# A change to a kernel

A Trainium2 kernel in raw Bass. Each change is traced through the code before it is run; then its result is given, and at the end why.

## The inputs

From the reference program:

~~~python
kernel_name = 'mk_adaln_attn_ffn_d1_seqx_r8_04c0f9'
~~~

The reference program's inputs, by name, type and shape:

~~~text
x: float32 [8, 128, 128]
itok_B_0_63: int32 [8]
condB_zX: float32 [8]
condB_zY: float32 [8]
condB_zR: float32 [8]
L0_cond_W: float32 [64, 128, 128]
L0_cond_b: float32 [64, 128]
L0_attn_Wq: float32 [128, 128]
L0_attn_bq: float32 [128]
L0_attn_Wk: float32 [128, 128]
L0_attn_bk: float32 [128]
L0_attn_Wv: float32 [128, 128]
L0_attn_bv: float32 [128]
L0_attn_Wo: float32 [128, 128]
L0_attn_bo: float32 [128]
L0_attn_Wq_lsr: float32 [16, 8, 32]
L0_attn_Wk_lsr: float32 [16, 8, 32]
L0_ffn_Wg: float32 [128, 8]
L0_ffn_W1: float32 [8, 128, 256]
L0_ffn_W2: float32 [8, 128, 256]
L0_ffn_W3: float32 [8, 256, 128]
~~~

## The kernel

This version passes the check below. Parts that the changes do not touch are left out, as marked.

~~~python
import concourse.bass as bass
from concourse import mybir
from contextlib import ExitStack
def adaln_attention_reaction_moe(
    nc: bass.Bass,
    x: bass.AP,
    category: bass.AP,
    coef_x: bass.AP,
    coef_y: bass.AP,
    coef_r: bass.AP,
    cond_w: bass.AP,
    cond_b: bass.AP,
    wq: bass.AP,
    bq: bass.AP,
    wk: bass.AP,
    bk: bass.AP,
    wv: bass.AP,
    bv: bass.AP,
    wo: bass.AP,
    bo: bass.AP,
    wq_lsr: bass.AP,
    wk_lsr: bass.AP,
# ... lines 23 to 27 left out
):
# ... lines 29 to 33 left out
    ALU = mybir.AluOpType
    ACT = mybir.ActivationFunctionType
    AX = mybir.AxisListType.X
    B, T, D = x.shape
    CATS = cond_w.shape[0]
    H, DH, RANK = wq_lsr.shape
    E, _, HID = w1.shape
    PAIRS = B // 2
    HALF = B // 2
    QR = 4
    QC = H // QR
    STEPS = 2 * B
    TOPK = 2
    SCALE = float(RANK) ** -0.5
    MASKED = -1e30
    REGION = B * T + 2 * T
    FIRST = 8
    MORE = 9
    TILES = FIRST + E + MORE
    ROWS = E * REGION + (MORE + 1) * T
    PARTS = 16
    PART = ROWS // PARTS
    BLANK_P = 120
    LINES = TOPK * B * T
    NOWHERE = 1 << 20
    PAY = D + 2
    GROUP = 4
    SIZES = [1, 1, 2, 4, 2, 4, 2, 3, 3, 3]
    GROUPS = len(SIZES)
    UNIT = [(0, 2), (2, 2), (4, 2), (6, 1), (7, 1)]
# ... lines 64 to 66 left out
    with ctx:
        def sb(name, shape, dt=F32):
            return ctx.enter_context(nc.sbuf_tensor(name, shape, dt))
        def pb(name, n=512):
            return ctx.enter_context(nc.psum_tensor(name, [128, n], F32))
        def sem(name):
            return ctx.enter_context(nc.semaphore(name))
# ... lines 74 to 124 left out
        w12_lo = sb("w12_lo", [D, E, 2 * HID], F32R)
        coef = sb("coef", [T, 2, B])
        xT = sb("xT", [D, B, T])
        hT = sb("hT", [D, B, T])
# ... lines 129 to 142 left out
        yT = sb("yT", [128, 2, T])
        x1 = sb("x1", [T, B, D + 2])
        side_sum = sb("side_sum", [T, 2, D])
        react = sb("react", [T, 2, D])
# ... lines 147 to 197 left out
        sorted_du = nc.dram_tensor("sorted_du", [ROWS, PAY], F32).ap()
        blank_rows = nc.dram_tensor("blank_rows", [PART, PAY], F32).ap()
        y_lines = nc.dram_tensor("y_lines", [LINES, D], F32).ap()
# ... lines 201 to 240 left out
        wk_mm = sem("wk_mm")
        wk_cp = sem("wk_cp")
        cols_cp = sem("cols_cp")
        cast_done = sem("cast_done")
        onehot_done = sem("onehot_done")
        cb_mm = sem("cb_mm")
        cb_cp = sem("cb_cp")
        coef_done = sem("coef_done")
        hi_done = sem("hi_done")
        lo_done = sem("lo_done")
        xbo_done = sem("xbo_done")
        xT_mm = sem("xT_mm")
        xT_cp = [sem("xT_cp0"), sem("xT_cp1")]
        hT_mm = sem("hT_mm")
        hT_cp = sem("hT_cp")
        q_mm = sem("q_mm")
        q_cp = sem("q_cp")
        k_mm = sem("k_mm")
        k_low = sem("k_low")
        k_high = sem("k_high")
        v_mm = sem("v_mm")
        v_cp = sem("v_cp")
        bv_mm = sem("bv_mm")
        bias_done = sem("bias_done")
        s_done = sem("s_done")
        max_done = sem("max_done")
        exp_done = sem("exp_done")
        pT_done = sem("pT_done")
        pT_cp = [sem("pT_cp0"), sem("pT_cp1")]
        av_done = sem("av_done")
        inv_done = sem("inv_done")
        inv_spread = sem("inv_spread")
        invT_mm = sem("invT_mm")
        pair_cp = sem("pair_cp")
        yT_cp = sem("yT_cp")
        o_done = sem("o_done")
        x1_done = sem("x1_done")
        x1_edges = sem("x1_edges")
        lap_done = sem("lap_done")
        side_done = sem("side_done")
        react_done = sem("react_done")
        rx_done = sem("rx_done")
        dup_done = sem("dup_done")
        du_done = sem("du_done")
        duT_mm = sem("duT_mm")
        lg_mm = sem("lg_mm")
        lg_cp = sem("lg_cp")
        top_done = sem("top_done")
        index_done = sem("index_done")
        index_f = sem("index_f")
        chosen_done = sem("chosen_done")
        gap_done = sem("gap_done")
        gap_tanh = sem("gap_tanh")
        pay_du = sem("pay_du")
        pay_gate = sem("pay_gate")
        pos_mm = sem("pos_mm")
        place_mul = sem("place_mul")
        place_sum = sem("place_sum")
        placed = sem("placed")
        count_cp = sem("count_cp")
        base_done = sem("base_done")
        table_step = sem("table_step")
        experts_known = sem("experts_known")
        rows_known = sem("rows_known")
        du_out = [sem("du_out0"), sem("du_out1")]
        x_in = [sem(f"x_in{g}") for g in range(GROUPS)]
        x_tr = sem("x_tr")
        x_hi = sem("x_hi")
        x_lo = sem("x_lo")
        uv_done = sem("uv_done")
        tanh_done = sem("tanh_done")
        silu_done = sem("silu_done")
        hid_done = sem("hid_done")
        turned = sem("turned")
        turn_cp = sem("turn_cp")
        y_done = sem("y_done")
        y_cp = sem("y_cp")
# ... lines 318 to 322 left out
        def s_bank(n, i):
            return ps_s[n % 2][:, 512 * i:512 * i + 512]
        def uv_bank(t):
            return ps_s[(t + 1) % 2][:, 0:512]
        x_bank = ps_s[0][:, 512:1024]
        def turned_x_bank(g):
            return ps_t[:, 256:384] if g == 1 else x_bank
        def turn_bank(t):
            return (ps_s[1][:, 512:768], ps_t[:, 0:256])[t % 2]
        y_bank = ps_t[:, 512:640]
        def tail_bank(u):
            return (ps_u, ps_u, ps_u, ps_s[0], ps_m)[u]
        def choice_bank(p):
            return ps_m if p == PAIRS - 1 else ps_u
        def inv_bank(u):
            return ps_s[1][:, 768:896] if u == 4 else ps_t[:, 512:512 + T * UNIT[u][1]]
        def inverse_step(u):
            return (5, 9, 13, 15)[u]
        def invT_copied(u):
            return (1, 3, 5, 6, 8)[u]
        def duT_copied(p):
            return (2, 4, 7, 9)[p]
        def units_of(p):
            return (1, 2, 3, 5)[p]
        def second_half_by_act(n):
            return n % 2 == 0 and n >= 6
        def first_tile(g):
            return sum(SIZES[:g])
        def group_of(t):
            return max(g for g in range(GROUPS) if first_tile(g) <= t)
        SECOND = group_of(FIRST)
        def turn_after(g):
            return first_tile(g) - 2
        def batches(u):
            return slice(UNIT[u][0], UNIT[u][0] + UNIT[u][1])
        def slots_of(u):
            return slice(UNIT[u][0] % 2, UNIT[u][0] % 2 + UNIT[u][1])
        def terms(u):
            if u < 3:
                return [part[:, slots_of(u), :] for part in (side_sum, react, react_x, du_part)]
            return [hT[:, 2 * i:2 * i + 2, :][:, slots_of(u), :] for i in range(4)]
        def y_tile(t):
            return xT[:, B - 1, :] if t == TILES - 1 else ring[:, t, :]
        def load_line(queue, p):
            queue.wait_ge(y_out[0], 16 * (FIRST + E))
            if p >= PAIRS // 2:
                queue.wait_ge(y_out[1], 16 * MORE)
                queue.wait_ge(res_done, p - 1)
            queue.dma_start(line[:, 2 * (p % 2):2 * (p % 2) + 2, :, :].rearrange("t b k d -> t b (k d)"),
                            y_lines[2 * TOPK * T * p:2 * TOPK * T * (p + 1), :]
                            .rearrange("(b t k) d -> t b (k d)", b=2, k=TOPK)).then_inc(line_in[p], 16)
        def store(queue, p):
            queue.wait_ge(res_done, p + 1)
            queue.dma_start(out[2 * p:2 * p + 2].rearrange("b t d -> t b d"), result[:, 2 * p:2 * p + 2, :])\
                 .then_inc(out_done, 16)
        def x_tile(t):
            return x_tiles[:, t, :]
        block = ctx.enter_context(nc.Block())
        @block.sync
        def _(sp):
            def gather_weights(batches):
                for b in batches:
                    cat = sp.value_load(cat_row[0:1, b:b + 1], min_val=0, max_val=CATS - 1)
                    sp.dma_start(cond_w_sb[:, b, :], cond_w[bass.ds(cat, 1), :, :].rearrange("a d h -> (a d) h"))\
                      .then_inc(in_cond_w[b], 16)
            def tile_rows(first, n):
                return [sp.value_load(row_tab[0:1, t:t + 1], min_val=0, max_val=ROWS - T)
                        for t in range(first, first + n)]
            def load_tile(t, row):
                sp.dma_start(x_tile(t), sorted_du[bass.ds(row, T), :]).then_inc(x_in[group_of(t)], 16)
# ... lines 393 to 430 left out
        def _(pool):
# ... lines 432 to 467 left out
            def second_difference():
                pool.memset(stencil[:, :], 0.0).then_inc(c_stencil, 1)
                for n, (first, size, base, value) in enumerate(
                        [(0, T, 0, -2.0), (0, T, 1, 1.0), (0, T, -1, 1.0), (0, 1, -1, 2.0), (T - 1, 1, 2 - T, 2.0)]):
                    pool.wait_ge(c_stencil, n + 1)
                    cells = stencil[:, first:first + size]
                    pool.affine_select(out=cells, in_=cells, compare_op=ALU.not_equal, fill=value,
                                       base=base, pattern=[[-1, size]], channel_multiplier=1).then_inc(c_stencil, 1)
            def empty_rows():
                pool.memset(blank, 0.0).then_inc(c_fill, 1)
                pool.wait_ge(c_fill, 1)
                pool.iota(blank[:, :, D:D + 1].bitcast(I32).rearrange("p j a -> p (j a)"), pattern=[[0, PART // BLANK_P]],
                          base=NOWHERE, channel_multiplier=0).then_inc(c_fill, 1)
# ... lines 481 to 506 left out
            def add_output_bias(half):
                pool.wait_ge(in_x[half], 16)
                part = slice(HALF * half, HALF * half + HALF)
                pool.tensor_tensor(xbo_all[:, part, :], x_nat[:, part, :],
                                   bo_rows[:, :].rearrange("t (a d) -> t a d", a=1).to_broadcast([T, HALF, D]),
                                   ALU.add).then_inc(xbo_done, 1)
            def round_w12(q):
                if q == 0:
                    pool.wait_ge(in_w12[0], 16)
                    pool.wait_ge(in_w12[1], 16)
                for e in (2 * q, 2 * q + 1):
                    for i in range(2):
                        last = pool.tensor_copy(w12_hi[:, e, HID * i:HID * i + HID], w12_nat[:, e, i, :])
                last.then_inc(hi_done, 1)
            def rest_of_w12(e):
                pool.wait_ge(hi_done, e // 2 + 1)
                for i in range(2):
                    last = pool.tensor_tensor(w12_lo[:, e, HID * i:HID * i + HID], w12_nat[:, e, i, :],
                                              w12_hi[:, e, HID * i:HID * i + HID].bitcast(F32), ALU.subtract)
                last.then_inc(lo_done, 1)
            def split_w12(q):
                round_w12(q)
                rest_of_w12(2 * q)
                rest_of_w12(2 * q + 1)
            def late_slots():
                pool.wait_ge(k_low, 2)
                for i in range(QC):
                    last = pool.tensor_scalar(k_slot[:, HALF:B, i, :], k_raw[:, :, :], slot_rows[:, i:i + 1], None, ALU.mult)
                last.then_inc(k_high, 1)
            def channel_terms(u):
                here = batches(u)
                sides, reacts, reacts_x, _ = terms(u)
                pool.wait_ge(x1_done, u + 1)
                pool.tensor_copy(x1[:, here, 0:D + 2:D + 1], x1[:, here, 2:D:D - 3]).then_inc(x1_edges, 1)
                if u in (1, 2):
                    pool.wait_ge(du_done, u)
                for i, b in enumerate(range(here.start, here.stop)):
                    last = pool.tensor_scalar(reacts[:, i, :], x1[:, b, 1:D + 1], coef[:, 0, b:b + 1],
                                              coef[:, 1, b:b + 1], ALU.mult, ALU.add)
                last.then_inc(react_done, 1)
                pool.wait_ge(x1_edges, u + 1)
                pool.tensor_tensor(sides, x1[:, here, 0:D], x1[:, here, 2:D + 2], ALU.add).then_inc(side_done, 1)
                pool.wait_ge(react_done, u + 1)
                pool.tensor_tensor(reacts_x, reacts, x1[:, here, 1:D + 1], ALU.mult).then_inc(rx_done, 1)
            def repeat_du(u):
                pool.wait_ge(du_done, u + 1)
                pool.tensor_copy(pay[:, batches(u), 1, 0:D], pay[:, batches(u), 0, 0:D]).then_inc(pay_du, 1)
            def carry_gates(p):
                pool.wait_ge(gap_tanh, p + 1)
                for k, sign in enumerate((0.25, -0.25)):
                    last = pool.tensor_scalar(pay[:, 2 * p:2 * p + 2, k, D + 1:D + 2],
                                              gap_t[:, :].rearrange("t (b a) -> t b a", a=1),
                                              sign, 0.25, ALU.mult, ALU.add)
                last.then_inc(pay_gate, 1)
            def send_tokens(p):
                pool.wait_ge(placed, p + 1)
                pool.wait_ge(pay_du, units_of(p))
                pool.wait_ge(pay_gate, p + 1)
                for b in range(2):
                    for k in range(TOPK):
                        pool.indirect_dma_start(
                            out=sorted_du, out_offset=bass.IndirectOffsetOnAxis(
                                ap=place_i[:, p, 2 * b + k:2 * b + k + 1], axis=0),
                            in_=pay[:, 2 * p + b, k, :], in_offset=None).then_inc(du_out[p // 2], 16)
            def return_tile(t):
                pool.wait_ge(y_cp, t + 1)
                pool.indirect_dma_start(
                    out=y_lines, out_offset=bass.IndirectOffsetOnAxis(
                        ap=x_tile(t)[:, D:D + 1].bitcast(I32), axis=0),
                    in_=y_tile(t), in_offset=None, bounds_check=LINES - 1, oob_is_err=False).then_inc(y_out[0 if t < FIRST + E else 1], 16)
            second_difference()
            empty_rows()
            routing_constants()
            pool.wait_ge(bias_done, 1)
            add_output_bias(0)
            split_w12(0)
            late_slots()
            split_w12(1)
            round_w12(2)
            channel_terms(0)
            add_output_bias(1)
            repeat_du(0)
            rest_of_w12(4)
            carry_gates(0)
            rest_of_w12(5)
            split_w12(3)
            channel_terms(1)
            pool.wait_ge(fill_out, 16)
            pool.wait_ge(c_lines, TOPK)
            send_tokens(0)
            repeat_du(1)
            carry_gates(1)
            send_tokens(1)
            channel_terms(2)
            channel_terms(3)
            channel_terms(4)
            carry_gates(2)
            send_tokens(2)
            carry_gates(3)
            send_tokens(3)
            for t in range(TILES):
                return_tile(t)
        @block.scalar
        def _(act):
            for i, w in enumerate((wq_lsr, wk_lsr)):
                act.dma_start(lsr_nat[:, i, :], w.rearrange("h d r -> (h d) r")).then_inc(in_lsr, 16)
            act.dma_start(wk_nat[:, :], wk).then_inc(in_wk, 16)
            act.dma_start(proj_w[:, 0, :], wq).then_inc(in_proj, 16)
            act.dma_start(proj_w[:, 1, :], wv).then_inc(in_proj, 16)
            act.wait_ge(in_cat, 16)
            for b in range(2, HALF):
                cat = act.value_load(cat_row[0:1, b:b + 1], min_val=0, max_val=CATS - 1)
                act.dma_start(cond_w_sb[:, b, :], cond_w[bass.ds(cat, 1), :, :].rearrange("a d h -> (a d) h"))\
                   .then_inc(in_cond_w[b], 16)
            def copy_q(half):
                bank = ps_u[:, :] if half else ps_s[0][:, 512:1024]
                act.wait_ge(q_mm, half + 1)
                nc.scalar.activation(qT[:, HALF * half:HALF * half + HALF, :],
                                     bank.rearrange("h (b t) -> h b t", b=HALF), ACT.Identity,
                                     bias=bq_slot[:, 0:1]).then_inc(q_cp, 1)
            def slots():
                act.wait_ge(k_mm, 2)
                for i in range(QC):
                    last = nc.scalar.activation(k_slot[:, 2:HALF, i, :], ps_t[:, 0:256].rearrange("h (b t) -> h b t", t=T),
                                                ACT.Identity, bias=bk_slot[:, i:i + 1], scale=slot_rows[:, i:i + 1])
                last.then_inc(k_high, 1)
            def spread_inverses(b):
                act.wait_ge(inv_done, b + 1)
                if b >= 2:
                    act.wait_ge(invT_mm, b // 2)
                nc.scalar.activation(inv_rep[:, b % 2, :].rearrange("i (h d) -> i h d", d=DH),
                                     inv_sum[:, b, :].rearrange("i (h a) -> i h a", a=1).to_broadcast([T, H, DH]), ACT.Copy)\
                    .then_inc(inv_spread, 1)
            def copy_probsT_half(n, i):
                act.wait_ge(pT_done, 2 * n + 1 + i)
                act.wait_ge(av_done, n - 1)
                nc.scalar.activation(probsT[:, n % 2, QC * i:QC * i + QC, :],
                                     ps_t[:, 512 * i:512 * i + 512].rearrange("j (c i) -> j c i", c=QC), ACT.Copy)\
                    .then_inc(pT_cp[i], 1)
            def first_residual(u):
                act.wait_ge(o_done, u + 1)
                nc.scalar.activation(x1[:, batches(u), 1:D + 1], tail_bank(u)[:, 0:T].rearrange("t (b d) -> t b d", b=1),
                                     ACT.Copy).then_inc(x1_done, 1)
            def repeat_du(u):
                act.wait_ge(du_done, u + 1)
                nc.scalar.activation(pay[:, batches(u), 1, 0:D], pay[:, batches(u), 0, 0:D], ACT.Copy).then_inc(pay_du, 1)
            def copy_v():
                act.wait_ge(v_mm, 1)
                act.wait_ge(c_zero, 1)
                nc.scalar.activation(
                    v_pad[:, 0:HALF * QC, :].rearrange("j n (r x) -> j n r x", x=32 + DH)[:, :, :, 0:DH],
                    ps_s[1][:, 0:512].rearrange("j (n r d) -> j n r d", r=QR, d=DH), ACT.Copy).then_inc(v_cp, 1)
            def exps(n, first, end):
                b, z = n // 2, n % 2
                for i in range(first, end):
                    if i % QC == 0:
                        act.wait_ge(max_done, 2 * n + i // QC + 1)
                    if i == 0 and n >= 3:
                        act.wait_ge(pT_done, 2 * (n - 2))
                    h = QC * (i % QC) + 2 * z + i // QC
                    last = nc.scalar.activation(probs[:, n % 3, i, :], ps_s[z][:, T * i:T * i + T], ACT.Exp,
                                                bias=neg_max[:, z, i:i + 1], accum_out=row_sum[:, b, h:h + 1])
                if end == 2 * QC:
                    last.then_inc(exp_done, 1)
            def copy_invT(u):
                act.wait_ge(invT_mm, u + 1)
                if u:
                    act.wait_ge(yT_cp, min(u, 3))
                nc.scalar.activation(invT[:, slots_of(u), :], inv_bank(u).rearrange("h (b i) -> h b i", i=T), ACT.Copy)\
                    .then_inc(pair_cp, 1)
            def copy_duT(p):
                act.wait_ge(duT_mm, p + 1)
                nc.scalar.activation(duT, choice_bank(p)[:, 0:256].rearrange("d (b s) -> d b s", b=2), ACT.Copy)\
                    .then_inc(pair_cp, 1)
            def tanh_gap(p):
                act.wait_ge(gap_done, p + 1)
                if p:
                    act.wait_ge(pay_gate, p)
                nc.scalar.activation(gap_t[:, :], gap[:, :], ACT.Tanh, scale=0.5).then_inc(gap_tanh, 1)
            def round_x(g):
                act.wait_ge(x_tr, g + 1)
                if g >= 2:
                    act.wait_ge(uv_done, first_tile(g - 1))
                n = SIZES[g]
                nc.scalar.activation(duT_hi[:, g % 2, 0:n, :],
                                     turned_x_bank(g)[:, 0:T * n].rearrange("d (n s) -> d n s", n=n),
                                     ACT.Copy).then_inc(x_hi, 1)
            def tanh_tile(t):
                act.wait_ge(uv_done, t + 1)
                if t >= 2:
                    act.wait_ge(silu_done, t - 1)
                nc.scalar.activation(tanh_u[:, t % 2, :], uv_bank(t)[:, 0:HID], ACT.Tanh, scale=0.5)\
                    .then_inc(tanh_done, 1)
            def copy_turned(t):
                act.wait_ge(turned, t + 1)
                if t >= 2:
                    act.wait_ge(y_done, t - 1)
                nc.scalar.activation(hiddenT[:, t % 2, :, :], turn_bank(t).rearrange("h (c s) -> h c s", c=2), ACT.Copy)\
                    .then_inc(turn_cp, 1)
            def weigh_tile(t):
                act.wait_ge(y_done, t + 1)
                nc.scalar.activation(y_tile(t), y_bank, ACT.Copy, scale=x_tile(t)[:, D + 1:D + 2])\
                    .then_inc(y_cp, 1)
            act.dma_start(proj_w[:, 2, :], wo).then_inc(in_wo, 16)
            act.wait_ge(c_id, 2)
            nc.scalar.activation(ident_b[:, :], ident[:, :], ACT.Copy).then_inc(c_id, 1)
            act.wait_ge(xT_mm, 2)
            nc.scalar.activation(xT[:, HALF:B, :], ps_s[0][:, 512:1024].rearrange("d (b t) -> d b t", b=HALF), ACT.Copy)\
                .then_inc(xT_cp[1], 1)
            act.wait_ge(cols_cp, 2)
            act.wait_ge(c_slots, 1)
            copy_q(0)
            slots()
            copy_v()
            for n in range(STEPS):
                if n == 1:
                    copy_q(1)
                if n % 4 == 0 and n >= 8:
                    copy_duT((n - 8) // 4)
                if n % 4 == 1 and n >= 9:
                    tanh_gap((n - 9) // 4)
                if n % 4 == 1 and n >= 5:
                    copy_invT((n - 5) // 4)
                if n == STEPS - 1:
                    copy_invT(3)
                exps(n, 0, QC)
                if n % 4 == 3 and n < STEPS - 1:
                    spread_inverses((n - 3) // 2)
                if n == STEPS - 2:
                    spread_inverses(B - 2)
                if n % 4 == 0 and n >= 4:
                    spread_inverses((n - 4) // 2 + 1)
                if n >= 2 and second_half_by_act(n - 2):
                    copy_probsT_half(n - 2, 1)
                exps(n, QC, 2 * QC)
            copy_probsT_half(STEPS - 2, 1)
            copy_duT(2)
            copy_probsT_half(STEPS - 1, 0)
            spread_inverses(B - 1)
            first_residual(3)
            copy_invT(4)
            repeat_du(2)
            tanh_gap(2)
            round_x(0)
            first_residual(4)
            round_x(1)
            repeat_du(3)
            tanh_tile(0)
            copy_duT(3)
            round_x(2)
            for t in range(1, TILES + 2):
                if t == 2:
                    tanh_gap(3)
                if t < TILES and t != FIRST:
                    tanh_tile(t)
                if t == 1:
                    repeat_du(4)
                if t >= 2:
                    weigh_tile(t - 2)
                if t - 1 < TILES:
                    copy_turned(t - 1)
                if t == FIRST:
                    round_x(SECOND)
                    tanh_tile(t)
                for g in range(3, GROUPS):
                    if g != SECOND and t == turn_after(g):
                        round_x(g)
            load_line(act, 3)
            store(act, 3)
        @block.vector
        def _(dve):
            def row_max(n, i):
                dve.wait_ge(s_done, n + 1)
                nc.vector.tensor_reduce(neg_max[:, n % 2, QC * i:QC * i + QC],
                                        s_bank(n, i).rearrange("i (c j) -> i c j", c=QC), AX, ALU.max, negate=True)\
                    .then_inc(max_done, 1)
            def copy_probsT_half(n, i):
                dve.wait_ge(pT_done, 2 * n + 1 + i)
                if n >= 2:
                    dve.wait_ge(av_done, n - 1)
                nc.vector.tensor_copy(probsT[:, n % 2, QC * i:QC * i + QC, :],
                                      ps_t[:, 512 * i:512 * i + 512].rearrange("j (c i) -> j c i", c=QC)).then_inc(pT_cp[i], 1)
            def slots():
                dve.wait_ge(k_mm, 1)
                for i in range(QC):
                    last = nc.vector.tensor_scalar(k_slot[:, 0:2, i, :], ps_s[0][:, 0:256].rearrange("h (b t) -> h b t", t=T),
                                                   bk_fold[:, 0:1], slot_rows[:, i:i + 1], ALU.add, ALU.mult)
                last.then_inc(k_low, 1)
            def late_keys():
                dve.wait_ge(k_mm, 3)
                nc.vector.tensor_scalar(k_raw[:, :, :], ps_u[:, :].rearrange("h (b t) -> h b t", t=T), bk_fold[:, 0:1],
                                        None, ALU.add).then_inc(k_low, 1)
            def bias_h(half):
                bank = ps_u[:, :] if half else ps_s[1][:, 512:1024]
                dve.wait_ge(hT_mm, half + 1)
                part = slice(HALF * half, HALF * half + HALF)
                nc.vector.tensor_tensor(hT[:, part, :], bank.rearrange("d (b t) -> d b t", b=HALF),
                                        cond_bias[:, part].rearrange("d (b a) -> d b a", a=1)
                                        .to_broadcast([D, HALF, T]), ALU.add).then_inc(hT_cp, 1)
            def late_values():
                dve.wait_ge(v_mm, 2)
                nc.vector.tensor_copy(
                    v_pad[:, HALF * QC:2 * HALF * QC, :].rearrange("j n (r x) -> j n r x", x=32 + DH)[:, :, :, 0:DH],
                    ps_u[:, :].rearrange("j (n r d) -> j n r d", r=QR, d=DH)).then_inc(v_cp, 1)
            def invert_sums(b):
                dve.wait_ge(exp_done, 2 * b + 2)
                nc.vector.reciprocal(inv_sum[:, b, :], row_sum[:, b, :]).then_inc(inv_done, 1)
            def norm_y(u):
                here = slots_of(u)
                dve.wait_ge(av_done, 2 * batches(u).stop)
                dve.wait_ge(pair_cp, invT_copied(u))
                if u:
                    dve.wait_ge(o_done, min(u, 3))
                nc.vector.tensor_tensor(yT[:, here, :],
                                        ps_m[:, T * here.start:T * here.stop].rearrange("h (b i) -> h b i", i=T),
                                        invT[:, here, :], ALU.mult).then_inc(yT_cp, 1)
            def first_residual(u):
                here, n = batches(u), UNIT[u][1]
                dve.wait_ge(o_done, u + 1)
                dve.wait_ge(xbo_done, here.start // HALF + 1)
                nc.vector.tensor_tensor(x1[:, here, 1:D + 1], tail_bank(u)[:, 0:T * n].rearrange("t (b d) -> t b d", b=n),
                                        xbo_all[:, here, :], ALU.add).then_inc(x1_done, 1)
            def diffuse_along(u):
                sides, _, reacts_x, parts = terms(u)
                dve.wait_ge(side_done, u + 1)
                dve.wait_ge(rx_done, u + 1)
                for i, b in enumerate(range(batches(u).start, batches(u).stop)):
                    last = nc.vector.scalar_tensor_tensor(parts[:, i, :], sides[:, i, :], coef_rows[:, 0, b:b + 1],
                                                          reacts_x[:, i, :], ALU.mult, ALU.add)
                last.then_inc(dup_done, 1)
            def diffuse(u):
                parts = terms(u)[3]
                dve.wait_ge(lap_done, u + 1)
                dve.wait_ge(dup_done, u + 1)
                for i, b in enumerate(range(batches(u).start, batches(u).stop)):
                    last = nc.vector.scalar_tensor_tensor(pay[:, b, 0, 0:D], tail_bank(u)[:, D * i:D * i + D],
                                                          coef_rows[:, 1, b:b + 1], parts[:, i, :], ALU.mult, ALU.add)
                last.then_inc(du_done, 1)
            def rank_experts(p):
                dve.wait_ge(lg_mm, p + 1)
                nc.vector.tensor_copy(logits[:, :, :], choice_bank(p)[:, 0:2 * E].rearrange("t (b e) -> t b e", b=2))
                for b in range(2):
                    last = nc.vector.max(top8[:, b, :], choice_bank(p)[:, E * b:E * b + E])
                last.then_inc(top_done, 1)
                dve.wait_ge(top_done, p + 1)
                if p:
                    dve.wait_ge(gap_tanh, p)
                nc.vector.tensor_tensor(gap[:, :].rearrange("t (b a) -> t b a", a=1), top8[:, :, 0:1],
                                        top8[:, :, 1:2], ALU.subtract).then_inc(gap_done, 1)
                for b in range(2):
                    last = nc.vector.max_index(top_i[:, b, :], top8[:, b, :], logits[:, b, :])
                last.then_inc(index_done, 1)
                dve.wait_ge(index_done, p + 1)
                nc.vector.tensor_copy(top_f[:, :, :], top_i[:, :, 0:2]).then_inc(index_f, 1)
                dve.wait_ge(index_f, p + 1)
                nc.vector.tensor_tensor(chosen_b[:, p, :, :], expert_f[:, :, :],
                                        top_f[:, :, :].rearrange("t b (k a) -> t (b k) a", a=1)
                                        .to_broadcast([T, 4, E]), ALU.is_equal).then_inc(chosen_done, 1)
            def find_places(p):
                dve.wait_ge(pos_mm, p + 1)
                if p % 2:
                    nc.vector.tensor_reduce(count[:, p // 2, :],
                                            choice_bank(p)[0:1, 4 * E:12 * E].rearrange("a (m e) -> a e m", e=E),
                                            AX, ALU.add).then_inc(count_cp, 1)
                nc.vector.tensor_tensor(place[:, :, :], choice_bank(p)[:, 0:4 * E].rearrange("t (m e) -> t m e", e=E),
                                        chosen_b[:, p, :, :], ALU.mult).then_inc(place_mul, 1)
                dve.wait_ge(place_mul, p + 1)
                nc.vector.tensor_reduce(place_f[:, :], place[:, :, :], AX, ALU.add).then_inc(place_sum, 1)
                dve.wait_ge(place_sum, p + 1)
                nc.vector.tensor_copy(place_i[:, p, :], place_f[:, :]).then_inc(placed, 1)
            def rate_tiles():
                dve.wait_ge(count_cp, 1)
                dve.wait_ge(c_route_f, 5)
                nc.vector.scalar_tensor_tensor(over[:, :, :], count[:, 0:1, :].to_broadcast([1, HALF, E]), 32.0,
                                               off_f[:, :, :], ALU.mult, ALU.subtract).then_inc(table_step, 1)
                nc.vector.tensor_tensor(behind[:, :], base_f[:, 0, :], count[:, 0, :], ALU.add).then_inc(table_step, 1)
                dve.wait_ge(table_step, 1)
                nc.vector.scalar_tensor_tensor(rated[:, :, :], over[:, :, :], 32.0 * T, order_f[:, :, :],
                                               ALU.min, ALU.subtract).then_inc(table_step, 1)
            def choose_tiles():
                dve.wait_ge(table_step, 3)
                nc.vector.max(best[:, :], rated[:, :, :].rearrange("a i e -> a (i e)")).then_inc(table_step, 1)
                dve.wait_ge(table_step, 4)
                nc.vector.max_index(best_i[:, :], best[:, :], rated[:, :, :].rearrange("a i e -> a (i e)"))\
                    .then_inc(table_step, 1)
            def tabulate_first():
                dve.wait_ge(table_step, 5)
                nc.vector.tensor_copy(best_f[:, :], best_i[:, :]).then_inc(table_step, 1)
                nc.vector.tensor_scalar(expert_tab[:, 0:FIRST], best_i[:, :].bitcast(I32), E - 1, None, ALU.bitwise_and)\
                    .then_inc(experts_known, 1)
                dve.wait_ge(experts_known, 1)
                nc.vector.tensor_scalar(far[:, :], expert_tab[:, 0:FIRST], float(REGION - T // E), None, ALU.mult)\
                    .then_inc(table_step, 1)
                dve.wait_ge(table_step, 7)
                nc.vector.scalar_tensor_tensor(row_tab[:, 0:FIRST], best_f[:, :], float(T // E), far[:, :],
                                               ALU.mult, ALU.add).then_inc(rows_known, 1)
            def count_first():
                nc.vector.tensor_scalar(taken[:, :, :], rated[:, :, :], best[:, FIRST - 1:FIRST], None, ALU.is_ge)\
                    .then_inc(table_step, 1)
                dve.wait_ge(table_step, 8)
                nc.vector.tensor_reduce(n_taken[:, :], taken[:, :, :].rearrange("a i e -> a e i"), AX, ALU.add)\
                    .then_inc(table_step, 1)
            def what_first_leave():
                dve.wait_ge(table_step, 9)
                nc.vector.scalar_tensor_tensor(front[:, 0:E], n_taken[:, :], float(T), base_f[:, 0, :], ALU.mult, ALU.add)\
                    .then_inc(table_step, 1)
                dve.wait_ge(table_step, 10)
                nc.vector.tensor_tensor(base_f[:, 1, :], behind[:, :], front[:, 0:E], ALU.max).then_inc(base_done, 1)
            def tabulate_second():
                nc.vector.tensor_copy(row_tab[:, FIRST:FIRST + E], front[:, 0:E]).then_inc(rows_known, 1)
            def what_is_apart():
                dve.wait_ge(base_done, 1)
                nc.vector.tensor_tensor(left[:, :], base_f[:, 1, :], front[:, 0:E], ALU.subtract).then_inc(table_step, 1)
                nc.vector.tensor_tensor(apart[:, :], front[:, 1:E + 1], front[:, 0:E], ALU.subtract).then_inc(table_step, 1)
                nc.vector.tensor_scalar(step_on[:, E:E + 1], front[:, 0:1], float(T), None, ALU.add).then_inc(table_step, 1)
            def count_more():
                dve.wait_ge(count_cp, 2)
                dve.wait_ge(table_step, 13)
                nc.vector.tensor_tensor(rest[:, :], left[:, :], count[:, 1, :], ALU.add).then_inc(table_step, 1)
                dve.wait_ge(table_step, 14)
                nc.vector.tensor_tensor(full[:, :, :], starts_f[:, :, :],
                                        rest[:, :].rearrange("a (e i) -> a e i", i=1).to_broadcast([1, E, B - 1]),
                                        ALU.is_lt).then_inc(table_step, 1)
                dve.wait_ge(table_step, 15)
                nc.vector.tensor_reduce(n_tiles[:, :], full[:, :, :], AX, ALU.add).then_inc(table_step, 1)
                dve.wait_ge(table_step, 16)
                nc.vector.tensor_tensor(up_to[:, :, :], upto[:, :, :],
                                        n_tiles[:, :].rearrange("a (i e) -> a i e", i=1).to_broadcast([1, E, E]),
                                        ALU.mult).then_inc(table_step, 1)
                nc.vector.scalar_tensor_tensor(step_on[:, 0:E], n_tiles[:, :], -float(T), apart[:, :], ALU.mult, ALU.add)\
                    .then_inc(table_step, 1)
            def tabulate_more():
                dve.wait_ge(table_step, 17)
                nc.vector.tensor_reduce(last_tile[:, :], up_to[:, :, :], AX, ALU.add).then_inc(table_step, 1)
                dve.wait_ge(table_step, 19)
                nc.vector.tensor_tensor(passed[:, :, 0:E], tile_f[:, :, :],
                                        last_tile[:, :].rearrange("a (i e) -> a i e", i=1).to_broadcast([1, MORE, E]),
                                        ALU.is_ge).then_inc(table_step, 1)
                dve.wait_ge(table_step, 20)
                nc.vector.tensor_reduce(n_passed[:, :], passed[:, :, 0:E], AX, ALU.add).then_inc(table_step, 1)
                nc.vector.tensor_tensor(gone[:, :, :], passed[:, :, :],
                                        step_on[:, :].rearrange("a (i e) -> a i e", i=1).to_broadcast([1, MORE, E + 1]),
                                        ALU.mult).then_inc(table_step, 1)
            def tabulate_last():
                dve.wait_ge(table_step, 21)
                nc.vector.tensor_scalar(expert_tab[:, FIRST + E:TILES], n_passed[:, :], float(E - 1), None, ALU.min)\
                    .then_inc(experts_known, 1)
                dve.wait_ge(table_step, 22)
                nc.vector.tensor_reduce(rows_gone[:, :], gone[:, :, :], AX, ALU.add).then_inc(table_step, 1)
                dve.wait_ge(table_step, 23)
                nc.vector.scalar_tensor_tensor(row_tab[:, FIRST + E:TILES], tile_f[:, :, 0], float(T), rows_gone[:, :],
                                               ALU.mult, ALU.add).then_inc(rows_known, 1)
            def rest_of_x(g):
                n = SIZES[g]
                dve.wait_ge(x_hi, g + 1)
                nc.vector.tensor_tensor(duT_lo[:, g % 2, 0:n, :],
                                        turned_x_bank(g)[:, 0:T * n].rearrange("d (n s) -> d n s", n=n),
                                        duT_hi[:, g % 2, 0:n, :].bitcast(F32), ALU.subtract).then_inc(x_lo, 1)
            def silu(t):
                dve.wait_ge(tanh_done, t + 1)
                nc.vector.scalar_tensor_tensor(silu_u[:, t % 2, :], tanh_u[:, t % 2, :], 1.0, uv_bank(t)[:, 0:HID],
                                               ALU.add, ALU.mult).then_inc(silu_done, 1)
            def gate_hidden(t):
                dve.wait_ge(silu_done, t + 1)
                if t >= 2:
                    dve.wait_ge(turned, t - 1)
                nc.vector.tensor_tensor(hidden[:, t % 2, :], silu_u[:, t % 2, :], uv_bank(t)[:, HID:2 * HID], ALU.mult)\
                    .then_inc(hid_done, 1)
            def add_lines(p):
                b = 2 * (p % 2)
                dve.wait_ge(line_in[p], 16)
                nc.vector.tensor_tensor(partial[:, b:b + 2, :], x1[:, 2 * p:2 * p + 2, 1:D + 1],
                                        line[:, b:b + 2, 0, :], ALU.add).then_inc(part_done, 1)
                dve.wait_ge(part_done, p + 1)
                nc.vector.tensor_tensor(result[:, 2 * p:2 * p + 2, :], partial[:, b:b + 2, :],
                                        line[:, b:b + 2, 1, :], ALU.add).then_inc(res_done, 1)
            nc.vector.memset(v_pad[:, :, :], 0.0).then_inc(c_zero, 1)
            dve.wait_ge(c_id, 2)
# ... lines 985 to 1006 left out
            nc.vector.scalar_tensor_tensor(
                fold[:, :].rearrange("k (h d) -> k h d", h=H), ps_t[:, 0:128].rearrange("k (h d) -> k h d", h=H), SCALE,
                head_rows[:, :, :].rearrange("k x (y a) -> k (x y) a", a=1).to_broadcast([128, H, DH]), ALU.mult, ALU.mult).then_inc(fold_cp, 1)
            dve.wait_ge(cb_mm, 1)
            nc.vector.tensor_copy(cond_bias[:, :], ps_m[:, 0:B]).then_inc(cb_cp, 1)
            nc.vector.tensor_reduce(slot_rows[:, :], head_rows[:, :, :], AX, ALU.add)\
                .then_inc(c_slots, 1)
            dve.wait_ge(cb_cp, 1)
# ... lines 1015 to 1020 left out
            dve.wait_ge(wk_cp, 2)
            nc.vector.tensor_scalar(bk_slot[:, :], slot_rows[:, :], bk_fold[:, 0:1], None, ALU.mult).then_inc(cols_cp, 1)
            slots()
            dve.wait_ge(wo_tr, 1)
            nc.vector.tensor_copy(proj_wT[:, 2, :], ps_m[:, 128:256]).then_inc(wo_cp, 1)
            def add_bias():
                dve.wait_ge(bv_mm, 1)
                dve.wait_ge(in_rows, 16)
                nc.vector.tensor_tensor(bo_rows[:, :], bo_rows[:, :], ps_m[:, 256:384], ALU.add).then_inc(bias_done, 1)
            def prepare_coefficients():
                dve.wait_ge(in_coef, 48)
                nc.vector.tensor_scalar(coef[:, 0, :], coef_rows[:, 2, :], -1.0, None, ALU.mult).then_inc(coef_done, 1)
                nc.vector.scalar_tensor_tensor(coef[:, 1, :], coef_rows[:, 0, :], -2.0, coef_rows[:, 2, :],
                                               ALU.mult, ALU.add).then_inc(coef_done, 1)
            for m in range(STEPS):
                if m % 4 == 0 and m >= 8:
# ... lines 1037 to 1046 left out
                    tabulate_first()
                row_max(m, 0)
                if m % 4 == 2 and m >= 6:
                    norm_y((m - 6) // 4)
                row_max(m, 1)
                if m == 0:
                    bias_h(1)
                    add_bias()
                if m == 1:
                    prepare_coefficients()
                if m == 2:
                    late_keys()
                if m % 4 == 1 and m >= 9:
                    find_places((m - 9) // 4)
                if m % 4 == 2:
                    invert_sums((m - 2) // 2)
                if m % 4 == 0 and m >= 4:
                    invert_sums((m - 4) // 2 + 1)
                if m >= 2:
                    copy_probsT_half(m - 2, 0)
                if m % 4 == 2 and m >= 6:
                    first_residual((m - 6) // 4)
                if m >= 2 and not second_half_by_act(m - 2):
                    copy_probsT_half(m - 2, 1)
            diffuse_along(2)
            diffuse(2)
            copy_probsT_half(STEPS - 2, 0)
            norm_y(3)
            invert_sums(B - 1)
            count_first()
            what_first_leave()
            copy_probsT_half(STEPS - 1, 1)
            rank_experts(2)
            norm_y(4)
            find_places(2)
            diffuse_along(3)
            diffuse(3)
            rest_of_x(0)
            diffuse_along(4)
            diffuse(4)
            rest_of_x(1)
            silu(0)
            gate_hidden(0)
            rank_experts(3)
            rest_of_x(2)
            for t in range(1, TILES):
                if t == FIRST:
                    rest_of_x(SECOND)
                silu(t)
                if t == 1:
                    find_places(3)
                gate_hidden(t)
                if t == 3:
                    tabulate_second()
                if t == 4:
                    what_is_apart()
                if t == 5:
                    count_more()
                if t == 6:
                    tabulate_more()
                if t == 7:
                    tabulate_last()
                if t in (TILES - 4, TILES - 2):
                    add_lines((t - TILES + 4) // 2)
                for g in range(3, GROUPS):
                    if g != SECOND and t == turn_after(g):
                        rest_of_x(g)
            add_lines(2)
            add_lines(3)
        @block.tensor
        def _(pe):
            mm = nc.tensor.matmul
            def transpose_x(half):
                pe.wait_ge(in_x[half], 16)
                for b in range(HALF):
                    last = nc.tensor.transpose(ps_s[0][:, 512 * half + T * b:512 * half + T * b + T],
                                               x_nat[:, HALF * half + b, :], ident[:, :])
                last.then_inc(xT_mm, 1)
            def condition(half):
                pe.wait_ge(xT_cp[half], 1)
                bank = ps_u[:, :] if half else ps_s[1][:, 512:1024]
                for b in range(HALF):
                    pe.wait_ge(in_cond_w[HALF * half + b], 16)
                    last = mm(bank[:, T * b:T * b + T], cond_w_sb[:, HALF * half + b, :],
                              xT[:, HALF * half + b, :], start=True, stop=True)
                last.then_inc(hT_mm, 1)
            def project_q(half):
                pe.wait_ge(hT_cp, half + 1)
                bank = ps_u[:, :] if half else ps_s[0][:, 512:1024]
                mm(bank, proj_wT[:, 0, :], hT[:, HALF * half:HALF * half + HALF, :],
                   start=True, stop=True).then_inc(q_mm, 1)
            def project_k(first, n, bank):
                mm(bank, wkT[:, :], hT[:, first:first + n, :], start=True, stop=True).then_inc(k_mm, 1)
            def project_v(half):
                bank = ps_u[:, :] if half else ps_s[1][:, 0:512]
                if half:
                    pe.wait_ge(k_low, 2)
                for b in range(HALF):
                    last = mm(bank[:, D * b:D * b + D], hT[:, HALF * half + b, :], proj_wT[:, 1, :],
                              start=True, stop=True)
                last.then_inc(v_mm, 1)
# ... lines 1148 to 1171 left out
            def transpose_probs_half(n, i):
                pe.wait_ge(exp_done, n + 1)
                if n == 0:
                    pe.wait_ge(k_high, 1)
                else:
                    pe.wait_ge(pT_cp[i], n)
                for u in range(4):
                    if i == 1 and n == inverse_step(u) - 2:
                        pe.wait_ge(pair_cp, invT_copied(u))
                for c in range(QC * i, QC * i + QC):
                    last = nc.tensor.transpose(ps_t[:, T * c:T * c + T], probs[:, n % 3, c, :], ident[:, :])
                last.then_inc(pT_done, 1)
# ... lines 1184 to 1200 left out
            def transpose_inverses(u):
                pe.wait_ge(inv_spread, batches(u).stop)
                if u == 4:
                    pe.wait_ge(exp_done, STEPS)
                else:
                    pe.wait_ge(pT_cp[1], inverse_step(u) - 2)
                for i, b in enumerate(range(batches(u).start, batches(u).stop)):
                    last = nc.tensor.transpose(inv_bank(u)[:, T * i:T * i + T], inv_rep[:, b % 2, :], ident[:, :])
                last.then_inc(invT_mm, 1)
            def project_out(u):
                pe.wait_ge(yT_cp, u + 1)
                for i, b in enumerate(range(batches(u).start, batches(u).stop)):
                    last = mm(tail_bank(u)[:, D * i:D * i + D], yT[:, b % 2, :], proj_wT[:, 2, :], start=True, stop=True)
                last.then_inc(o_done, 1)
            def start_residual(u):
                if u == 3:
                    pe.wait_ge(exp_done, STEPS - 1)
                    pe.wait_ge(xbo_done, 2)
                else:
                    pe.wait_ge(yT_cp, u + 1)
                mm(tail_bank(u)[:, 0:D], ident[:, :], xbo_all[:, UNIT[u][0], :], start=True, stop=False)
            def end_residual(u):
                pe.wait_ge(yT_cp, u + 1)
                mm(tail_bank(u)[:, 0:D], yT[:, UNIT[u][0] % 2, :], proj_wT[:, 2, :], start=False, stop=True)\
                    .then_inc(o_done, 1)
            def laplace_tokens(u):
                pe.wait_ge(x1_done, u + 1)
                mm(tail_bank(u)[:, 0:T * UNIT[u][1]], stencil[:, :], x1[:, batches(u), 1:D + 1], start=True, stop=True)\
                    .then_inc(lap_done, 1)
            def transpose_du(p):
                pe.wait_ge(du_done, units_of(p))
                for b in range(2):
                    last = nc.tensor.transpose(choice_bank(p)[:, T * b:T * b + T], pay[:, 2 * p + b, 0, 0:D], ident[:, :])
                last.then_inc(duT_mm, 1)
            def score_experts(p):
                pe.wait_ge(pair_cp, duT_copied(p))
                for b in range(2):
                    last = mm(choice_bank(p)[:, E * b:E * b + E], duT[:, b, :], w_gate_sb[:, :], start=True, stop=True)
                last.then_inc(lg_mm, 1)
# ... lines 1240 to 1247 left out
                def everywhere(q, i, first):
                    mm(into[:, first:4, :], ones_b[:, :],
                       chosen_b[:, q, i:i + 1, :].to_broadcast([T, 4 - first, E]),
                       start=False, stop=False, skip_group_check=True)
# ... lines 1252 to 1262 left out
            def turn_x(g):
                pe.wait_ge(x_in[g], 16 * SIZES[g])
                if g == 0:
                    pe.wait_ge(exp_done, STEPS - 1)
                elif g == 1:
                    pe.wait_ge(pT_cp[0], STEPS)
                else:
                    pe.wait_ge(x_lo, g)
                for i in range(SIZES[g]):
                    last = nc.tensor.transpose(turned_x_bank(g)[:, T * i:T * i + T], x_tile(first_tile(g) + i)[:, 0:D],
                                               ident[:, :])
                last.then_inc(x_tr, 1)
            def load_expert(t):
                if FIRST <= t < FIRST + E:
                    return t - FIRST
                if t in (0, FIRST + E):
                    pe.wait_ge(experts_known, 2 if t else 1)
                return pe.value_load(expert_tab[0:1, t:t + 1], min_val=0, max_val=E - 1)
            def of_expert(e):
                return slice(e, e + 1) if isinstance(e, int) else bass.ds(e, 1)
# ... lines 1283 to 1301 left out
            def turn_hidden(t):
                pe.wait_ge(hid_done, t + 1)
                if t == 0:
                    pe.wait_ge(pair_cp, invT_copied(4))
                if t == 1:
                    pe.wait_ge(pT_cp[0], STEPS)
                if t >= 2:
                    pe.wait_ge(turn_cp, t - 1)
                for c in range(2):
                    last = nc.tensor.transpose(turn_bank(t)[:, T * c:T * c + T], hidden[:, t % 2, 128 * c:128 * c + 128],
                                               ident[:, :])
                last.then_inc(turned, 1)
            def expert_down(t, e):
                pe.wait_ge(turn_cp, t + 1)
                if t:
                    pe.wait_ge(y_cp, t)
                for c in range(2):
                    last = mm(y_bank, hiddenT[:, t % 2, c, :],
                              w3_sb[:, of_expert(e), c, :].rearrange("h a d -> h (a d)"), start=c == 0, stop=c == 1)
                last.then_inc(y_done, 1)
            def keep_busy(n, bank):
                for _ in range(n):
                    nc.tensor.transpose(bank[:, 0:128], ident[:, :], ident[:, :])
# ... lines 1325 to 1463 left out
_INS = ["x", "itok_B_0_63", "condB_zX", "condB_zY", "condB_zR", "L0_cond_W", "L0_cond_b", "L0_attn_Wq", "L0_attn_bq",
        "L0_attn_Wk", "L0_attn_bk", "L0_attn_Wv", "L0_attn_bv", "L0_attn_Wo", "L0_attn_bo", "L0_attn_Wq_lsr",
        "L0_attn_Wk_lsr", "L0_ffn_Wg", "L0_ffn_W1", "L0_ffn_W2", "L0_ffn_W3"]
_OUT = ((8, 128, 128), "float32")
def kernel(**inputs):
# ... lines 1469 to 1474 left out
    for name in _INS:
        a = _np.ascontiguousarray(inputs[name])
        arrays[f"in_{name}_dram"] = a
        args.append(nc.dram_tensor(f"in_{name}_dram", a.shape, _mybir.dt.from_np(a.dtype), kind="ExternalInput").ap())
    shape, dtype = _OUT
    args.append(nc.dram_tensor("out_dram", shape, _mybir.dt.from_np(_np.dtype(dtype)), kind="ExternalOutput").ap())
# ... lines 1481 to 1484 left out
~~~

## The check

Each version is built for the chip and then run in the instruction-level simulator with its race detector on. The run must end, and the outputs must be finite and agree with the reference within bounds. A version can fail by a data race, a semaphore race, a deadlock, NaN or inf, wrong values, a read of memory that it has not written, or a refusal by the build. The simulator fills memory that was never written with NaN and refuses most reads of bytes that still belong to an earlier tile.

## Change 1, to the kernel above

~~~diff
--- before.py
+++ after.py
@@ -599,7 +599,6 @@
             send_tokens(1)
             channel_terms(2)
             channel_terms(3)
-            channel_terms(4)
             carry_gates(2)
             send_tokens(2)
             carry_gates(3)
@@ -650,6 +649,13 @@
             def repeat_du(u):
                 act.wait_ge(du_done, u + 1)
                 nc.scalar.activation(pay[:, batches(u), 1, 0:D], pay[:, batches(u), 0, 0:D], ACT.Copy).then_inc(pay_du, 1)
+            def last_reaction():
+                u, b = 4, UNIT[4][0]
+                act.wait_ge(x1_done, u + 1)
+                nc.scalar.activation(x1[:, batches(u), 0:D + 2:D + 1], x1[:, batches(u), 2:D:D - 3], ACT.Copy)\
+                    .then_inc(x1_edges, 1)
+                nc.scalar.activation(terms(u)[1], x1[:, batches(u), 1:D + 1], ACT.Identity,
+                                     bias=coef[:, 1, b:b + 1], scale=coef[:, 0, b:b + 1]).then_inc(react_done, 1)
             def copy_v():
                 act.wait_ge(v_mm, 1)
                 act.wait_ge(c_zero, 1)
@@ -749,6 +755,7 @@
             tanh_gap(2)
             round_x(0)
             first_residual(4)
+            last_reaction()
             round_x(1)
             repeat_du(3)
             tanh_tile(0)
@@ -826,6 +833,14 @@
                 dve.wait_ge(xbo_done, here.start // HALF + 1)
                 nc.vector.tensor_tensor(x1[:, here, 1:D + 1], tail_bank(u)[:, 0:T * n].rearrange("t (b d) -> t b d", b=n),
                                         xbo_all[:, here, :], ALU.add).then_inc(x1_done, 1)
+            def last_terms():
+                u = 4
+                sides, reacts, reacts_x, _ = terms(u)
+                dve.wait_ge(x1_edges, u + 1)
+                nc.vector.tensor_tensor(sides, x1[:, batches(u), 0:D], x1[:, batches(u), 2:D + 2], ALU.add)\
+                    .then_inc(side_done, 1)
+                dve.wait_ge(react_done, u + 1)
+                nc.vector.tensor_tensor(reacts_x, reacts, x1[:, batches(u), 1:D + 1], ALU.mult).then_inc(rx_done, 1)
             def diffuse_along(u):
                 sides, _, reacts_x, parts = terms(u)
                 dve.wait_ge(side_done, u + 1)
@@ -1082,6 +1097,7 @@
             diffuse_along(3)
             diffuse(3)
             rest_of_x(0)
+            last_terms()
             diffuse_along(4)
             diffuse(4)
             rest_of_x(1)
~~~

### Trace

1. Hunks, in order.
- Pool drops `channel_terms(4)`: one increment each of x1_edges, react_done, side_done and rx_done leaves that queue.
- Act gains the definition `last_reaction`: it touches x1 batch 7, `terms(4)[1]`, coef, x1_done, x1_edges and react_done.
- Act calls it between `first_residual(4)` and `round_x(1)`.
- Dve gains `last_terms`: `terms(4)[0]`, `terms(4)[2]`, x1_edges, side_done, react_done and rx_done.
- Dve calls it between `rest_of_x(0)` and `diffuse_along(4)`.

2. Addresses and operands. `UNIT[4]` is (7, 1), so `batches(4)` is 7:8 and `slots_of(4)` is 1:2. `terms(4)` selects hT batches 1, 3, 5 and 7 for sides, reacts, reacts_x and parts. Unit 3 has slots 0:1 and selects hT batches 0, 2, 4 and 6, so the units are disjoint. With D = 128, `2:D:D - 3` is columns 2 and 127, and `0:D + 2:D + 1` is columns 0 and 129, giving [128, 1, 2] on both sides. The reaction is [128, 1, 128] on both sides. Bias and scale are [128, 1] SBUF operands; the Trainium skill's ScalarE page gives `func(scale * in + bias)` with per-partition pointers. The value is coef0 * x1 + coef1, as the Pool `tensor_scalar` computed. All operands are legal SBUF fp32.

3. Are x1 and coef written before Act reads them? Columns 1 to 128 of batch 7 are written by Act's `first_residual(4)`, and `act.wait_ge(x1_done, u + 1)` waits for 5, the total of three Dve and two Act increments. That covers the same-engine read. Dve writes coef at m = 1, before its `first_residual` calls, whose x1_done increments the total of 5 requires; Dve is an in-order queue. The edge write at columns 0 and 129 does not overlap the reaction's read at 1 to 128. This closes on the wait for 5.

4. Are the Dve reads safe? `last_terms` waits for x1_edges 5. Increments are Pool units 0 to 3 (four) plus Act (one), so 5 is reached only when all are in. Columns 1 to 128 are covered too, because Act's edge copy itself waited for x1_done 5. react_done 5 likewise needs Pool's four and Act's one, so hT batch 3 is complete. `diffuse_along(4)` then waits for side_done 5 and rx_done 5, which cover the same-engine reads of hT batches 1 and 5.

5. Do Dve's new side_done and rx_done increments disturb earlier waits? `diffuse_along(3)` waits for side_done 4 and rx_done 4. It stands earlier in Dve's queue, before `last_terms`, so the waits pass with Pool's four increments only. Dve's own follow afterwards. These two semaphores are sound.

6. Now x1_edges and react_done at unit 3. Pool's `channel_terms(3)` increments x1_edges after the edge copy of batch 6, then runs the reaction, then does `pool.wait_ge(x1_edges, u + 1)`, which is 4. Before the change, all increments were Pool's, in program order, so 4 meant units 0 to 3. Now the value 4 can also be 3 from Pool plus 1 from Act. Is Act's increment ordered after Pool's fourth?

7. Following Act's queue backward from `last_reaction`:
- `first_residual(4)` waits for o_done 5, which printed `end_residual(4)` gives after yT_cp 5.
- yT_cp 5 is Dve's `norm_y(4)`, which stands before `diffuse_along(3)` on Dve. Its waits are av_done 16, pair_cp 8 and o_done 3.
- `round_x(0)` waits for x_tr 1; tiles come from tokens sent earlier.
- `tanh_gap(2)` waits for gap_done 3 and pay_gate 2; Pool's `carry_gates(1)` precedes `channel_terms(2)`.
- `repeat_du(2)` waits for du_done 3, which through `diffuse_along(2)` requires Pool's unit 2 to be finished.

So Act is ordered after Pool's third x1_edges increment. None of these waits requires Pool's fourth.

8. Who consumes Pool's unit 3? Side_done 4 and rx_done 4 are consumed by Dve's `diffuse_along(3)`, which comes after `norm_y(4)` and leads to du_done 4 and then x_lo 1. A chain back to Act before `last_reaction` would have to pass through PE: o_done 5 or x_tr 1 would have to be issued behind a PE instruction that waits for du_done 4 or x_lo 1. `end_residual(4)` and `laplace_tokens(3)` have no such wait (yT_cp and x1_done). PE's main sequence and `expert_up` are left out, so a queue position there cannot be ruled out, but no printed line gives the order.

9. Consequence for unit 3. With Pool at 3, Act's increment can make x1_edges 4 while Pool's edge copy of batch 6 is still in flight. Pool's `tensor_tensor(sides, x1[:, here, 0:D], ...)` could then read columns 0 and 129 before the copy has landed. The skill's GPSIMD page says a wait on completion is what orders such work where it crosses cores; here the kernel relies on that wait. Similarly `pool.wait_ge(react_done, 4)` can be met by Act's react_done, before Pool's own reacts for batch 6 are written. Two different increments can therefore meet each wait.

10. Is the schedule merely unlikely? Pool's `channel_terms(3)` starts at x1_done 4, which Act gives at `first_residual(3)`, well before `last_reaction`, so values will probably be right in simulated time. Timing is not an ordering, and the check has a race detector.

11. Remaining places. No deadlock shows: Act waits on nothing new that depends on `last_terms`; Dve's `last_terms` needs Act's `first_residual(4)`, whose o_done 5 rests on the earlier `norm_y(4)`. Pool's `carry_gates(2)` waits for gap_tanh 3, given earlier on Act. Removing unit 4 from Pool leaves `send_tokens(3)` gated by pay_du 5 and pay_gate 4, still produced. No new storage is allocated. PSUM is not touched by the new instructions.

12. Weighing: operands, addresses and totals at 5 are sound. The one fault is the shared counters x1_edges and react_done: Pool's unit-3 waits for 4 can be met by Act's unit-4 increments, with no printed edge between them. Unless the unseen PE order supplies one, a semaphore race should be reported, ahead of any wrong value.

Verdict before the run: it fails with a semaphore race (chance of passing: 25 in 100).

### Result

The version failed with a semaphore race.

~~~text
SemaphoreRace: Activation (I-1172) increments semaphore 184:x1_edges from 4 to 5 and is not ordered after Pool (I-728)'s wait for it >= 4, which can be met by Pool (I-725) (incremented it to 4) and also by this update: on hardware the wait may pass after either.
~~~

## Trying a fix

Step 9 found it: Act (I-1172) takes `x1_edges` from 4 to 5 unordered after Pool's edge copy (I-725) or wait for 4 (I-728). `react_done` has the same slip. Waiting for `rx_done` 4 in `last_reaction` orders Act behind both Pool waits; `side_done` 4 precedes the second.

~~~diff
--- before.py
+++ after.py
@@ -652,4 +652,5 @@
             def last_reaction():
                 u, b = 4, UNIT[4][0]
+                act.wait_ge(rx_done, u)
                 act.wait_ge(x1_done, u + 1)
                 nc.scalar.activation(x1[:, batches(u), 0:D + 2:D + 1], x1[:, batches(u), 2:D:D - 3], ACT.Copy)\
~~~

Pool's fourth `rx_done` increment follows both unit 3 waits, so both Act increments come after them. Dve's fifth `rx_done` needs `react_done` 5 and so follows the new wait. A deadlock is unlikely: `channel_terms(3)` needs `x1_done` 4, given by `first_residual(3)` earlier on Act, and Pool's preceding work does not need `last_reaction`. Remaining risks are left-out users of these counters and the changed rounding of the reaction. Chance of passing: 88 in 100.

The patched version passed the check.

The pass confirms that the added wait removes the race and brings no deadlock or wrong value; the patched version was not run on a chip. The wait cures the fault but adds more order than needed: Act's unit 4 edge copy, reaction and later queue work now stand behind Pool's whole unit 3 product, an overlap given up. Unit 4 stays off Pool. The `react_done` half was never reported by itself, so its need is not proven by a run.

## Why change 1 failed

The message rests on this rule: an increment that a wait does not count, but that can also meet it in place of one that it counts, must be ordered after that wait, or after the increments that it counts. Before the change Pool's queue supplied this, as unit 4's increments stood behind unit 3's waits; on Act, the `x1_edges` increment is ordered after neither Pool's unit 3 wait nor Pool's fourth increment. Chip harm is unclear: the edge copy and the sum use the same partitions, and the Trainium skill's GPSIMD page warns of partitions that another core wrote.

The trace in hindsight. The verdict was right. Step 6 raised the deciding question, and step 9 answered it. Of the counts, step 3's three Dve and two Act increments, step 7's 16, 8 and 3 for `norm_y(4)`, and step 11's five for pay_du hold on a recount.

Step 8 left open an order through PE's unprinted sequence; the message settles that there is none. The react_done half of step 9 has the same construction, but the failing run named only x1_edges. Step 5's shared side_done and rx_done remain in the patched version, which bears that step out.

To carry over. When one unit's work moves to another engine but keeps incrementing a shared counter, check every wait on that counter that does not count the moved increment: where the new increment can also meet the wait in place of one that it counts, it must be ordered after the wait or after the increments that it counts, or it needs its own semaphore, or the wait must be raised to count it too.
